# A change to a kernel

A Trainium2 kernel in raw Bass. Each change is traced through the code before it is run; then its result is given, and at the end why.

## The inputs

From the reference program:

~~~python
kernel_name = 'mk_macaron_d1_jaxref_r8_1f7e15'
_drawn_inputs = setup_inputs
def setup_inputs(seed: int=0):
    np.random.seed(seed)
    _w = jnp.asarray
    def _L0_attn_setup():
        import jax, jax.numpy as jnp
        import numpy as np
        from math import log2, floor
        HEADS = 16
        DIM_HEAD = 64
        SCALE = DIM_HEAD ** (-0.5)
        def _get_slopes(heads):
            def pow2_slopes(n):
                start = 2 ** (-2 ** (-(log2(n) - 3)))
                return [start * start ** i for i in range(n)]
            if log2(heads).is_integer():
                return pow2_slopes(heads)
            c = 2 ** floor(log2(heads))
            return pow2_slopes(c) + pow2_slopes(2 * c)[0::2][:heads - c]
        key = jax.random.key(seed)
        k1, k2, k3 = jax.random.split(key, 3)
        b, n, dim = (2, 256, 128)
        inner = HEADS * DIM_HEAD
        x = jax.random.normal(k1, (b, n, dim), dtype=jnp.float32)
        w_qkv = jax.random.normal(k2, (dim, 3 * inner), dtype=jnp.float32) * dim ** (-0.5)
        w_out = jax.random.normal(k3, (inner, dim), dtype=jnp.float32) * inner ** (-0.5)
        b_out = jnp.zeros((dim,), dtype=jnp.float32)
        return {'x': x, 'w_qkv': w_qkv, 'w_out': w_out, 'b_out': b_out}
    _L0_attn_in = _L0_attn_setup()
    def _L0_ffn_setup():
        import jax, jax.numpy as jnp
        import numpy as np
        import math
        BETA = 0.9
        THRESHOLD = 1.0
        NUM_STEPS = 5
        ALPHA = 2.0
        @jax.custom_vjp
        def spike_fn(u):
            return (u > 0).astype(u.dtype)
        def _spike_fwd(u):
            return (spike_fn(u), u)
        def _spike_bwd(u, g):
            s = jnp.pi / 2.0 * ALPHA * u
            return (g * (ALPHA / 2.0) / (1.0 + s * s),)
        spike_fn.defvjp(_spike_fwd, _spike_bwd)
        key = jax.random.key(seed)
        k1, k2, k3 = jax.random.split(key, 3)
        n_embd = 128
        x = jax.random.normal(k1, (4, 256, n_embd), dtype=jnp.float32)
        W_fc = jax.random.normal(k2, (4 * n_embd, n_embd), dtype=jnp.float32) / math.sqrt(n_embd)
        W_proj = jax.random.normal(k3, (n_embd, 4 * n_embd), dtype=jnp.float32) / math.sqrt(4 * n_embd)
        return {'x': x, 'W_fc': W_fc, 'W_proj': W_proj}
    _L0_ffn_in = _L0_ffn_setup()
    _d = {'L0_attn_x': _L0_attn_in['x'], 'L0_attn_w_qkv': _L0_attn_in['w_qkv'], 'L0_attn_w_out': _L0_attn_in['w_out'], 'L0_attn_b_out': _L0_attn_in['b_out'], 'L0_ffn_W_fc': _L0_ffn_in['W_fc'], 'L0_ffn_W_proj': _L0_ffn_in['W_proj']}
    _x0 = _d['L0_attn_x']
    _d['L0_attn_x'] = jax.random.normal(jax.random.fold_in(jax.random.key(seed), 1), (16, 512, 128), dtype=_x0.dtype)
    del _x0
    return _d
def setup_inputs(seed=0):
    import zlib
    import numpy as np
    out = dict(_drawn_inputs(seed))
    spreads = {'L0_attn_b_out': (0.0, 0.1)}
    factors = {}
    for name, (base, spread) in spreads.items():
        noise = np.random.default_rng([zlib.crc32(name.encode()), seed]).standard_normal(out[name].shape)
        drawn = base * np.exp(spread * noise) if base else spread * noise
        out[name] = jnp.asarray(drawn.astype(out[name].dtype))
    for name, factor in factors.items():
        out[name] = (out[name] * factor).astype(out[name].dtype)
    return out
~~~

## The kernel

This version passes the check below. Parts that the changes do not touch are left out, as marked.

~~~python
from contextlib import ExitStack
import concourse.bass as bass
from concourse import mybir
ALU = mybir.AluOpType
ACT = mybir.ActivationFunctionType
F32 = mybir.dt.float32
F32R = mybir.dt.float32r
P = 128
B, N, C = 16, 512, 128
HEADS, DH = 16, 64
F = 4 * C
NT = N // P
FC = F // P
PAIRS = HEADS // 2
INNER = HEADS * DH
SCALE = DH ** -0.5
EPS = 1e-5
BETA, THRESHOLD, STEPS = 0.9, 1.0, 5
SLOPES = [2.0 ** (-0.5 * (h + 1)) for h in range(HEADS)]
MASKED = 3.0e38
TILES = [[(1, 3)], [(1, 2)], [(0, 3)], [(0, 2)], [(1, 1), (0, 1)], [(1, 0), (0, 0)]]
BEATS = len(TILES)
SEG = {hi: n for n, hi in enumerate(x for t in TILES for x in t)}
SEG_TILE = {hi: k for k, t in enumerate(TILES) for hi in t}
WIDTH = [(i + 1) * P for i in range(NT)]
PCOL = [sum(WIDTH[i + 1:]) for i in range(NT)]
# ... lines 27 to 38 stand in the diff
    for t, runs in enumerate(TRUNS):
        col = 0
        for hh, jj in runs:
            if (hh, jj) == (h, j):
# ... lines 43 to 67 stand in the diff
        def sb(name, shape, dt=F32):
            return ctx.enter_context(nc.sbuf_tensor(name, shape, dt))
# ... lines 70 to 77 stand in the diff
                return score_bank[2]
            return (turn_bank + side_bank)[i] if kind[:2] == "fc" else score_bank[i]
        ident = sb("ident", [P, P])
        minus_half = sb("minus_half", [P, NT])
        eps = sb("eps", [P, NT])
        alibi = sb("alibi", [P, HEADS, N])
        wq_hi = sb("wq_hi", [P, INNER], F32R)
        wq_lo = sb("wq_lo", [P, INNER], F32R)
        wk_hi = sb("wk_hi", [P, INNER], F32R)
# ... lines 87 to 93 stand in the diff
        bias = sb("bias", [P, C])
        x_in = sb("x_in", [P, 2, NT, C])
        x1b = sb("x1b", [P, 2, NT, C])
        x1 = sb("x1", [P, NT, C])
        x2 = sb("x2", [P, NT, C])
        x3 = sb("x3", [P, NT, C])
        xn = sb("xn", [P, NT, C])
        stats = sb("stats", [P, 3, NT, 6])
        meanvar = sb("meanvar", [P, 3, NT, 2])
        vareps = sb("vareps", [P, 3, NT])
        rstd = sb("rstd", [P, 3, NT])
# ... lines 105 to 117 left out
        vals = sb("vals", [P, 2, NT, 4 * DH])
        negsc = sb("negsc", [P, 3, N])
        negmax = sb("negmax", [P, 2, 8])
        sums = sb("sums", [P, 2, 8])
# ... lines 122 to 132 stand in the diff
        s_keys = [[sem(f"s_keys_{n}{h}") for h in range(2)] for n in ("even", "odd")]
        s_twice = [[sem(f"s_twice_{n}{h}") for h in range(2)] for n in ("even", "odd")]
        s_xin = [sem("s_xin_even"), sem("s_xin_odd")]
        s_const, s_const0, s_dist0, s_wT = (sem(n) for n in ("s_const", "s_const0", "s_dist0", "s_wT"))
# ... lines 137 to 143 stand in the diff
            {w: sem(f"{n}{w}") for w in (1, 3)} for n in ("s_fc", "s_relu", "s_hid", "s_y", "s_ysb", "s_spk"))
        s_stats, s_mv, s_ve, s_rstd, s_xn, s_xT, s_xhi, s_xlo = (
            {w: sem(f"{n}{w}") for w in (1, 2, 3)}
            for n in ("s_stats", "s_mv", "s_ve", "s_rstd", "s_xn", "s_xT", "s_xhi", "s_xlo"))
# ... lines 148 to 153 stand in the diff
                eng.wait_ge(semaphore, value)
        def tile_no(b, p, k):
            return b * (PAIRS * BEATS) + (p * BEATS + k + 1)
        def turn_no(b, p, t):
            return b * (PAIRS * len(TRUNS)) + (p * len(TRUNS) + t + 1)
        def pair_no(b, p):
            return b * PAIRS + (p + 1)
# ... lines 161 to 166 left out
        def pv_no(b, p, n):
            return b * (PAIRS * NT) + (p * NT + n + 1)
# ... lines 169 to 174 left out
        def before(b, p, back):
            return (b, p - back) if p >= back else (b - 1, p - back + PAIRS)
        def exists(b, p):
            return not isinstance(b, int) or (0 <= b < B)
        def freed(kind, i, b, s):
# ... lines 180 to 184 left out
            if kind in ("t1", "t2", "t3"):
                return s_xlo[int(kind[1])], b + 1
            if kind in ("fc1", "fc3"):
# ... lines 188 to 215 stand in the diff
        def side_at(s, k, offsets):
            s, k = (s, k) if k >= 0 else (s - 1, BEATS - 1)
            return [(n, kind, i, off, s) for n, (ss, kk, kind, i, off) in enumerate(SIDE)
                    if (ss, kk) == (s, k) and off in offsets]
        block = ctx.enter_context(nc.Block())
        @block.sync
        def _(sp):
            xt = x.rearrange("b (t p) c -> b p t c", p=P)
            ot = out.rearrange("b (t p) c -> b p t c", p=P)
            def load_x(b, par):
                wait(sp, s_x1, b - 1)
                sp.dma_start(x_in[:, par, :, :], xt[b] if isinstance(b, int) else
                             xt[bass.ds(b, 1)].rearrange("b p t c -> (b p) t c")).then_inc(s_xin[par], 16)
            def store_x(b):
                wait(sp, s_x3, b + 1)
                sp.dma_start(ot[b] if isinstance(b, int) else
                             ot[bass.ds(b, 1)].rearrange("b p t c -> (b p) t c"), x3[:, :, :]).then_inc(s_stored, 16)
            def place(b, p):
# ... lines 234 to 249 left out
                def top_keys():
                    sp.wait_ge(s_keys[par][1], keys_no(b, p, 1))
                    sp.dma_start(keys[low, par, 0, :].bitcast(F32), k_lo[top, :].bitcast(F32)).then_inc(s_keys[par][0], 16)
# ... lines 253 to 262 left out
            def slots(b, par, last):
                if last >= 2:
                    load_x(b + 2, par)
# ... lines 266 to 279 stand in the diff
                for ahead in range(2):
# ... lines 281 to 286 stand in the diff
                sp.dma_start(ot[B - 1][:, tiles, :], x3[:, tiles, :]).then_inc(s_stored, 16)
            sp.wait_ge(s_stored, 16 * (B + 1))
        @block.tensor
        def _(pe):
# ... lines 291 to 296 left out
            def scores(b, p, k, par):
                first, i = TILES[k][0]
                if i == NT - 1 and (b, p) == (0, 0):
                    pe.wait_ge(s_first[first], 2)
# ... lines 301 to 304 left out
                rows = slice(i * P, (i + 1) * P)
                width = max(WIDTH[i], 2 * P)
                for n, (h, _) in enumerate(TILES[k]):
                    dst = score_bank[k % 3][:, score_col(k, n):score_col(k, n) + width]
                    pe.matmul(dst, q_hi[:, p % 2, h, rows], keys[:, p % 2, h, 0:width], start=True, stop=False)
                    mm = pe.matmul(dst, q_lo[:, p % 2, h, rows], keys[:, p % 2, h, 0:width], start=False, stop=True)
                mm.then_inc(s_scores, 1)
            def turn(b, p, t):
                pe.wait_ge(s_norm, tile_no(b, p, TNEEDS[t]))
                n = len(TRUNS) * p + t
                bb, pp = before(b, p, 1)
                prev = turn_no(b, p, t - 2)
                wait(pe, s_turned_out, prev)
                col = 0
                for h, j in TRUNS[t]:
                    for i in range(j, NT):
                        mm = pe.transpose(turn_bank[n % 2][:, col:col + P],
# ... lines 322 to 337 stand in the diff
                mm.then_inc(s_pv, 1)
            def qk_tile(dst, kind, b, p, par):
# ... lines 340 to 345 left out
            def v_tile(dst, q, i, par):
                for n in range(2):
                    rows = slice((2 * i + n) * P, (2 * i + n + 1) * P)
                    cols = slice(q * 4 * DH, (q + 1) * 4 * DH)
                    mm = product3(dst[:, n * 4 * DH:(n + 1) * 4 * DH], xa_hi[:, par, rows], xa_lo[:, par, rows],
                                  wv_hi[:, cols], wv_lo[:, cols])
                mm.then_inc(s_v, 1)
            def norm_turn(dst, w, b):
                pe.wait_ge(s_xn[w], b + 1)
                for t in range(NT):
                    mm = pe.transpose(dst[:, t * P:(t + 1) * P], xn[:, t, :], ident[:, :])
                mm.then_inc(s_xT[w], 1)
            def fc_tile(dst, w, i, b):
                if i == 0:
                    pe.wait_ge(s_xhi[w], b + 1)
                rows = slice(i * P, (i + 1) * P)
                product3(dst, wfc_hi[:, rows], wfc_lo[:, rows], xf_hi[:, :], xf_lo[:, :],
                         (s_xlo[w], b + 1) if i == 0 else None).then_inc(s_fc[w], 1)
            def y_tile(dst, w, half, b):
                for i in range(FC):
                    pe.wait_ge(s_hid[w], b * FC + (i + 1))
                    for t in range(2):
                        rows = slice((2 * half + t) * P, (2 * half + t + 1) * P)
# ... lines 369 to 386 stand in the diff
                dst = (bank or side_bank[n % 2])[:, :]
                b, par = b + off, (par + off) % 2
                if kind in "qk":
                    qk_tile(dst, kind, b, (s + 1) % PAIRS, par)
                elif kind == "v":
                    v_tile(dst, s // 2, i, par)
                elif kind in ("t1", "t2", "t3"):
                    norm_turn(dst, int(kind[1]), b)
                elif kind in ("fc1", "fc3"):
# ... lines 396 to 421 stand in the diff
            def chain(b, names):
                for n, (s, _, kind, i, off) in enumerate(SIDE):
                    if kind in names:
                        side(n, kind, i, 0, b, s, b % 2, None, end_bank(kind, i))
            def head():
                pe.wait_ge(s_const, 2)
                for ready, raw, bank in ((s_wfc, fc_raw, score_bank[0]), (s_wproj, proj_raw, score_bank[1])):
                    pe.wait_ge(ready, 16)
                    for m in range(FC):
                        mm = pe.transpose(bank[:, m * P:(m + 1) * P], raw[:, m * P:(m + 1) * P], ident[:, :])
                    mm.then_inc(s_wT, 1)
# ... lines 433 to 450 left out
                             (s_xlo[2], 1) if m == 0 else None).then_inc(s_dup, 1)
                pe.wait_ge(s_wvlo, 1)
# ... lines 453 to 481 stand in the diff
                chain(b, ("fc3", "y3"))
            run(pe, slot, head, tail)
        @block.vector
        def _(dve):
            def bias_wait(b, p, k):
                dve.wait_ge(s_scores, tile_no(b, p, k))
            def bias_max(b, p, k):
                col = 0
                for n, (h, i) in enumerate(TILES[k]):
                    src = score_bank[k % 3][:, score_col(k, n):score_col(k, n) + WIDTH[i]]
# ... lines 492 to 495 left out
                ins.then_inc(s_biased, 1)
            def recip(b, p, k):
                dve.wait_ge(s_exp, tile_no(b, p, k))
# ... lines 499 to 504 left out
            def aggregate(w, b):
# ... lines 506 to 508 left out
            def normalise(w, src, b):
# ... lines 510 to 522 left out
            spike_ops = 3 * (STEPS - 1) + 1
            def spike_step(w, b, n, half=None):
                cols, made, base = slice(0, N), s_spk[w], (b - 1 if w == 1 else b) * spike_ops
                if half is not None:
                    cols = slice(half * N // 2, (half + 1) * N // 2)
                    made, base = s_spk_half[half], (0 if w == 1 else spike_ops)
                if n < 2:
                    dve.wait_ge(s_ysb[w], b * 2 + (1 if half == 0 else 2))
                else:
                    dve.wait_ge(made, base + (n if n % 3 != 1 else n - 1))
                mem, sign, fires = (ysb, 1.0, ALU.is_gt) if n < 3 else (negmem, -1.0, ALU.is_lt)
                if n == 0:
                    ins = dve.tensor_scalar(spikes[:, cols], mem[:, cols], THRESHOLD, None, fires)
                elif n % 3 == 0:
                    ins = dve.scalar_tensor_tensor(out=spikes[:, cols], in0=mem[:, cols], scalar=sign * THRESHOLD, in1=spikes[:, cols],
                                                   op0=fires, op1=ALU.add)
                elif n % 3 == 1:
                    ins = dve.scalar_tensor_tensor(out=drive[:, cols], in0=mem[:, cols], scalar=sign * BETA, in1=ysb[:, cols],
                                                   op0=ALU.mult, op1=ALU.add)
                else:
                    ins = dve.scalar_tensor_tensor(out=negmem[:, cols], in0=mem[:, cols], scalar=sign * THRESHOLD, in1=drive[:, cols],
                                                   op0=fires, op1=ALU.subtract)
                ins.then_inc(made, 1)
# ... lines 546 to 549 left out
            def block_by_halves(dst, src, w, b, done):
                def finish(half):
                    tiles = slice(half * NT // 2, (half + 1) * NT // 2)
                    dve.wait_ge(s_spk_half[half], spike_ops * (1 if w == 1 else 2))
                    dve.scalar_tensor_tensor(
                        out=dst[:, tiles, :], in0=spikes[:, half * N // 2:(half + 1) * N // 2].rearrange("p (t c) -> p t c", c=C),
                        scalar=0.5 / STEPS, in1=src[:, tiles, :], op0=ALU.mult,
                        op1=ALU.add).then_inc(s_block_half if half == 0 else done, 1)
# ... lines 558 to 568 left out
            def stats2(b, par):
                dve.wait_ge(s_x1, b + 1)
# ... lines 571 to 587 stand in the diff
                    p = (s + 1) % PAIRS
                    dve.wait_ge(s_qhi, qk_no(b, p))
                    dve.tensor_tensor(q_lo[:, p % 2, 0, :], src, q_hi[:, p % 2, 0, :].bitcast(F32), ALU.subtract).then_inc(s_qlo, 1)
                elif kind == "k":
                    p = (s + 1) % PAIRS
                    dve.wait_ge(s_khi, qk_no(b, p))
                    bb, pp = before(b, p, 1)
                    for h in range(2):
                        wait(dve, s_keys[pp % 2][h], keys_no(bb, pp, h))
                    dve.tensor_tensor(k_lo[:, :], src, keys[:, p % 2, 0, :].bitcast(F32), ALU.subtract).then_inc(s_klo, 1)
                elif kind in ("t1", "t2", "t3"):
                    w = int(kind[1])
# ... lines 600 to 608 stand in the diff
                        dve.wait_ge(s_xin[npar], (nb - npar) * 8 + 16)
                        stats_of(1, x_in[:, npar, :, :], nb)
                    if (s, k) == LN1["normalise"]:
                        normalise(1, x_in[:, npar, :, :], nb)
# ... lines 613 to 619 left out
                    if (s, k) == LN2["normalise"]:
                        normalise(2, x1, nb)
                if -1 in offsets:
                    if (s, k) == LN3["stats"]:
# ... lines 624 to 634 stand in the diff
                    for at, w, off in AGGREGATE:
                        if at == (s, k) and off in offsets:
                            dve.wait_ge(s_stats[w], b + off + 1)
                    if exists(b, s):
                        bias_wait(b, s, k)
                    last = (b, s, k - 2) if k >= 2 else (*before(b, s, 1), BEATS + k - 2)
                    if exists(*last[:2]):
                        recip(*last)
                    if exists(b, s):
                        bias_max(b, s, k)
                    for at, w, off in AGGREGATE:
# ... lines 646 to 651 stand in the diff
                return [n for n, x in enumerate(SIDE) if x[2:4] == (kind, i)][0]
            def head():
                dve.wait_ge(s_xin[0], 16)
                stats_of(1, x_in[:, 0, :, :], 0)
                dve.wait_ge(s_stats[1], 1)
                aggregate(1, 0)
                dve.wait_ge(s_wfc_hi, 1)
                dve.tensor_tensor(wfc_lo[:, :], score_bank[0][:, :], wfc_hi[:, :].bitcast(F32), ALU.subtract).then_inc(s_wfc_lo, 1)
# ... lines 660 to 664 left out
                def weights_low(m, hi, lo):
                    dve.wait_ge(s_whi, m + 1)
                    dve.scalar_tensor_tensor(out=lo[:, :], in0=w_raw[:, m * INNER:(m + 1) * INNER], scalar=-SCALE if m == 0 else 1.0,
                                             in1=hi[:, :].bitcast(F32), op0=ALU.mult, op1=ALU.subtract).then_inc(s_wlo, 1)
# ... lines 669 to 675 left out
                dve.wait_ge(s_stats[2], 1)
# ... lines 677 to 681 left out
                for m, (h, kind) in enumerate(FIRST):
                    dve.wait_ge(s_dup_hi, m + 1)
                    bank = first_bank[m]
                    if kind == "q":
                        ins = dve.tensor_tensor(q_lo[:, 0, h, :], bank[:, :], q_hi[:, 0, h, :].bitcast(F32), ALU.subtract)
                    else:
                        ins = dve.tensor_tensor(keys[DH:P, 0, h, :], bank[DH:P, :], keys[DH:P, 0, h, :].bitcast(F32), ALU.subtract)
                    ins.then_inc(s_first[h], 1)
                dve.wait_ge(s_alibi, 1)
            def tail():
# ... lines 692 to 704 stand in the diff
                low_half(number("t3"), "t3", 0, b, 0, b % 2, end_bank("t3", 0))
                for i in range(FC):
                    dve.wait_ge(s_relu[3], b * FC + (i + 1))
                    dve.tensor_tensor(hid[:, i, :], hid[:, i, :], hid[:, i, :], ALU.mult).then_inc(s_hid[3], 1)
                wait(dve, s_stored, b * 16)
                block_by_halves(x3[:, :, :], x2[:, :, :], 3, b, s_x3)
            run(dve, slot, head, tail)
        @block.scalar
# ... lines 713 to 718 stand in the diff
                col = 0
                for h, i in TILES[k]:
# ... lines 721 to 723 left out
                                         accum_out=sums[:, p % 2, seg:seg + 1])
                    col += WIDTH[i]
# ... lines 726 to 739 stand in the diff
                    p = (s + 1) % PAIRS
                    dst, made, done = (q_hi, s_q, s_qhi) if kind == "q" else (keys, s_k, s_khi)
                    act.wait_ge(made, qk_no(b, p))
                    act.copy(dst[:, p % 2, 0, :], src).then_inc(done, 1)
                elif kind == "v":
                    q = s // 2
                    act.wait_ge(s_v, v_no(b, q, i))
                    wait(act, s_pv, pv_no(b, 2 * q - 3, NT - 1))
                    act.copy(vals[:, q % 2, 2 * i:2 * i + 2, :], src.rearrange("p (t n) -> p t n", t=2)).then_inc(s_vals, 1)
                elif kind in ("t1", "t2", "t3"):
# ... lines 750 to 752 left out
                    if w == 1:
                        wait(act, s_fc[3], (b - 2) * FC)
                    if w == 3:
                        wait(act, s_fc[1], (b + 2) * FC + FC if not isinstance(b, int) else (min(b + 2, B - 1) + 1) * FC)
                    act.copy(hi, src).then_inc(s_xhi[w], 1)
                elif kind in ("fc1", "fc3"):
                    w = int(kind[2])
                    act.wait_ge(s_fc[w], b * FC + (i + 1))
                    if i == 0:
                        if w == 1:
                            wait(act, s_y[3], (b - 2) * 2)
                        else:
                            wait(act, s_y[1], (b + 3 if not isinstance(b, int) else min(b + 3, B)) * 2)
                    act.activation(hid[:, i, :], src, ACT.Relu).then_inc(s_relu[w], 1)
                elif kind in ("y1", "y3"):
                    w = int(kind[1])
                    act.wait_ge(s_y[w], b * 2 + (i + 1))
                    if w == 1:
                        wait(act, s_x3, b - 2)
# ... lines 772 to 779 stand in the diff
                                high_half(n, kind, i, b + off, ss, (par + off) % 2)
                        elif part == "T":
# ... lines 782 to 789 stand in the diff
                for n, (s, _, kind, i, off) in enumerate(SIDE):
                    if kind in names:
                        high_half(n, kind, i, b, s, b % 2, end_bank(kind, i))
            def head():
                act.wait_ge(s_wT, 1)
                act.copy(wfc_hi[:, :], score_bank[0][:, :]).then_inc(s_wfc_hi, 1)
                act.wait_ge(s_wT, 2)
                act.copy(wproj[:, :, :].rearrange("p t c -> p (t c)"), score_bank[1][:, :]).then_inc(s_wproj_out, 1)
# ... lines 798 to 802 left out
                chain(0, ("t1", "fc1", "y1"))
                act.wait_ge(s_wqkv, 16)
                act.mul(wq_hi[:, :], w_raw[:, 0:INNER], -SCALE).then_inc(s_whi, 1)
# ... lines 806 to 811 stand in the diff
                for h in range(HEADS):
# ... lines 813 to 827 left out
                act.wait_ge(s_wvlo, 1)
# ... lines 829 to 838 stand in the diff
        def _(pool):
            def norm(b, p, k):
                pool.wait_ge(s_rsum, tile_no(b, p, k))
# ... lines 842 to 849 left out
            def inverse_std(w, b):
                pool.wait_ge(s_mv[w], b + 1)
                pool.tensor_tensor(vareps[:, w - 1, :], meanvar[:, w - 1, :, 1], eps[:, :], ALU.add).then_inc(s_ve[w], 1)
                pool.wait_ge(s_ve[w], b + 1)
                pool.tensor_tensor(rstd[:, w - 1, :], vareps[:, w - 1, :], minus_half[:, :], ALU.pow).then_inc(s_rstd[w], 1)
            def slot(b, s, par, offsets):
                for k in range(BEATS):
                    for at, w, off in ((LN1["rstd"], 1, 1), (LN3["rstd"], 3, -1), (LN2["rstd"], 2, 1)):
                        if at == (s, k) and off in offsets:
                            inverse_std(w, b + off)
                    last = (b, s, k - 2) if k >= 2 else (*before(b, s, 1), BEATS + k - 2)
                    if exists(*last[:2]):
                        norm(*last)
                    for n, kind, i, off, _ in side_at(s, k - 1, offsets):
                        if kind in ("fc1", "fc3"):
                            square(int(kind[2]), i, b + off)
            def head():
                pool.memset(ident[:, :], 0.0).then_inc(s_const0, 1)
# ... lines 868 to 875 left out
                pool.affine_select(out=dist, in_=dist, compare_op=ALU.is_ge, fill=MASKED, base=N - P,
                                   pattern=[[-1, N]], channel_multiplier=1).then_inc(s_const, 1)
                pool.wait_ge(s_const, 1)
                inverse_std(1, 0)
                inverse_std(2, 0)
# ... lines 881 to 886 stand in the diff
                                   bias[:, :].rearrange("p (t c) -> p t c", t=1).to_broadcast([P, NT, C]), ALU.add).then_inc(s_x1b, 1)
            def tail():
                for k in range(BEATS - 2, BEATS):
# ... lines 890 to 912 left out
~~~

## The check

Each version is built for the chip and then run in the instruction-level simulator with its race detector on. The run must end, and the outputs must be finite and agree with the reference within bounds. A version can fail by a data race, a semaphore race, a deadlock, NaN or inf, wrong values, a read of memory that it has not written, or a refusal by the build. The simulator fills memory that was never written with NaN and refuses most reads of bytes that still belong to an earlier tile.

## Change 1, to the kernel above

~~~diff
--- before.py
+++ after.py
@@ -27,12 +27,12 @@
 PHEAD = sum(WIDTH)
 TRUNS = [[(1, 2), (0, 2)], [(1, 1), (1, 3)], [(0, 1), (0, 3)], [(1, 0)], [(0, 0)]]
 TNEEDS = [max(SEG_TILE[h, i] for h, j in runs for i in range(j, NT)) for runs in TRUNS]
-TRING = 8
+TRING = 10
 TBEAT = [[1, 2, 4, 5, 5]] * PAIRS
-ATTBEAT = [4] * PAIRS
-PVBEAT = [4] * PAIRS
-PEORDER = [["DPT", "TPD", "TDP", "PTD", "TPD", "PTD"]] * PAIRS
-ACTORDER = [["STAE"] * BEATS] * PAIRS
+ACCBEAT = [6, 5, 6, 6, 6, 6, 6, 5]
+OUTEV = (2, 0)
+PEORDER = [["ADT", "TAD", "TDA", "ATD", "TDA", "ATD"]] * PAIRS
+ACTORDER = [["STE"] * BEATS] * PAIRS
 PVORDER = [0, 1, 2, 3]
 PVLAST = [max(PVORDER.index(j) for _, j in runs) for runs in TRUNS]
 def place_of(h, j):
@@ -43,25 +43,27 @@
                 return t, col
             col += (NT - jj) * P
 SIDE = [
-    (0, 1, "k", 0, 0), (0, 1, "q", 0, 0), (0, 4, "v", 0, 0), (0, 4, "t1", 0, 1), (0, 5, "v", 1, 0),
-    (1, 0, "fc1", 0, 1), (1, 1, "k", 0, 0), (1, 2, "q", 0, 0), (1, 4, "fc1", 1, 1), (1, 4, "fc1", 2, 1),
-    (1, 5, "out", 0, -1),
-    (2, 0, "out", 1, -1), (2, 0, "fc1", 3, 1), (2, 2, "y1", 0, 1), (2, 3, "q", 0, 0), (2, 3, "k", 0, 0),
-    (2, 4, "y1", 1, 1), (2, 4, "out", 2, -1), (2, 5, "v", 0, 0),
-    (3, 0, "q", 0, 0), (3, 1, "out", 3, -1), (3, 2, "k", 0, 0), (3, 4, "v", 1, 0),
-    (4, 0, "k", 0, 0), (4, 0, "q", 0, 0), (4, 3, "t3", 0, -1), (4, 4, "v", 0, 0), (4, 4, "fc3", 0, -1),
-    (4, 5, "v", 1, 0),
-    (5, 0, "q", 0, 0), (5, 1, "k", 0, 0), (5, 3, "fc3", 1, -1), (5, 4, "fc3", 2, -1), (5, 4, "fc3", 3, -1),
-    (6, 0, "k", 0, 0), (6, 1, "y3", 0, -1), (6, 1, "y3", 1, -1), (6, 1, "q", 0, 0), (6, 3, "t2", 0, 1),
-    (6, 5, "v", 0, 0),
-    (7, 0, "v", 1, 0), (7, 1, "q", 0, 1), (7, 2, "k", 0, 1),
+    (0, 1, "k", 0, 0), (0, 1, "q", 0, 0), (0, 3, "pv", 0, 0), (0, 4, "v", 0, 0), (0, 4, "t1", 0, 1),
+    (0, 5, "v", 1, 0),
+    (1, 0, "fc1", 0, 1), (1, 1, "k", 0, 0), (1, 2, "q", 0, 0), (1, 3, "pv", 0, 0), (1, 4, "fc1", 1, 1),
+    (1, 4, "fc1", 2, 1),
+    (2, 0, "fc1", 3, 1), (2, 1, "ot", 0, -1), (2, 2, "y1", 0, 1), (2, 3, "q", 0, 0), (2, 3, "k", 0, 0),
+    (2, 4, "pv", 0, 0), (2, 4, "y1", 1, 1), (2, 5, "v", 0, 0),
+    (3, 0, "q", 0, 0), (3, 1, "t3", 0, -1), (3, 2, "k", 0, 0), (3, 3, "pv", 0, 0), (3, 4, "v", 1, 0),
+    (4, 0, "k", 0, 0), (4, 0, "q", 0, 0), (4, 2, "fc3", 0, -1), (4, 3, "pv", 0, 0), (4, 4, "v", 0, 0),
+    (4, 4, "fc3", 1, -1), (4, 5, "v", 1, 0),
+    (5, 0, "q", 0, 0), (5, 1, "k", 0, 0), (5, 2, "fc3", 2, -1), (5, 3, "pv", 0, 0), (5, 4, "fc3", 3, -1),
+    (6, 0, "k", 0, 0), (6, 1, "y3", 0, -1), (6, 1, "q", 0, 0), (6, 2, "y3", 1, -1), (6, 3, "pv", 0, 0),
+    (6, 3, "t2", 0, 1), (6, 5, "v", 0, 0),
+    (7, 0, "v", 1, 0), (7, 1, "q", 0, 1), (7, 2, "k", 0, 1), (7, 3, "pv", 0, 0),
 ]
 FIRST = [(1, "q"), (1, "k"), (0, "q"), (0, "k")]
+STORE = 2
 SPIKE1 = [(2, 5), (2, 5), (3, 0), (3, 1), (3, 4), (3, 4), (4, 4), (4, 4), (4, 4), (4, 4), (5, 0), (5, 3), (5, 4), (5, 4)]
 SPIKE3 = [(6, 3), (6, 3), (6, 3), (6, 5), (6, 5), (7, 0), (7, 1), (7, 1), (7, 2), (7, 3), (7, 3), (7, 5), (7, 5), (7, 5)]
 LN1 = dict(stats=(0, 1), aggregate=(0, 2), rstd=(0, 3), normalise=(0, 3))
 LN2 = dict(stats=(5, 4), aggregate=(6, 0), rstd=(6, 1), normalise=(6, 1))
-LN3 = dict(stats=(3, 2), aggregate=(3, 3), rstd=(3, 4), normalise=(3, 4))
+LN3 = dict(stats=(2, 4), aggregate=(2, 5), rstd=(2, 5), normalise=(3, 0))
 def macaron_kernel(nc: bass.Bass, x, w_qkv, w_out, b_out, w_fc, w_proj, out):
     ctx = ExitStack()
     with ctx:
@@ -70,8 +72,7 @@
         def sem(name):
             return ctx.enter_context(nc.semaphore(name))
         banks = [ctx.enter_context(nc.psum_tensor(f"bank{i}", [P, 512], F32)) for i in range(8)]
-        score_bank, turn_bank, pv_bank, side_bank = banks[0:3], banks[3:5], banks[5], banks[6:8]
-        last_out_bank = side_bank + score_bank[0:2]
+        score_bank, turn_bank, out_bank, side_bank = banks[0:3], banks[3:5], banks[5], banks[6:8]
         first_bank = turn_bank + side_bank
         def end_bank(kind, i):
             if kind[0] == "t":
@@ -87,7 +88,8 @@
         wk_lo = sb("wk_lo", [P, INNER], F32R)
         wv_hi = sb("wv_hi", [P, INNER], F32R)
         wv_lo = sb("wv_lo", [P, INNER], F32R)
-        wo = sb("wo", [P, PAIRS, C])
+        wo_hi = sb("wo_hi", [P, PAIRS, C], F32R)
+        wo_lo = sb("wo_lo", [P, PAIRS, C], F32R)
         wfc_hi = sb("wfc_hi", [P, F], F32R)
         wfc_lo = sb("wfc_lo", [P, F], F32R)
         wproj = sb("wproj", [P, FC, C])
@@ -122,11 +124,14 @@
         rsum = sb("rsum", [P, 2, 8])
         prob = sb("prob", [P, 2, 2, PHEAD])
         probT = sb("probT", [P, TRING, N])
-        attT = sb("attT", [P, PAIRS + 2, N])
+        att_hi = sb("att_hi", [P, 2, N], F32R)
+        att_lo = sb("att_lo", [P, 2, N], F32R)
+        outT = sb("outT", [P, N])
         twice_view = queries[:, 1, :, :, :].rearrange("p h l n -> p (h l n)")
         def weights_twice(kind, low, h):
             return (("qk".index(kind) * 2 + low) * 2 + h) * P
         w_raw = prob[:, :, :, :].rearrange("p a h n -> p (a h n)")[:, 0:3 * INNER]
+        wo_raw = prob[:, :, :, :].rearrange("p a h n -> p (a h n)")[:, 3 * INNER:4 * INNER]
         dist = probT[:, 5, :]
         fc_raw, proj_raw = probT[:, 0, :], probT[:, 1, :]
         s_wfc, s_wproj, s_wqkv, s_wo, s_stored = (sem(n) for n in ("s_wfc", "s_wproj", "s_wqkv", "s_wo", "s_stored"))
@@ -137,7 +142,7 @@
         s_wfc_hi, s_wfc_lo, s_wproj_out, s_whi, s_wlo, s_alibi = (
             sem(n) for n in ("s_wfc_hi", "s_wfc_lo", "s_wproj_out", "s_whi", "s_wlo", "s_alibi"))
         s_scores, s_biased, s_exp, s_rsum, s_norm = (sem(n) for n in ("s_scores", "s_biased", "s_exp", "s_rsum", "s_norm"))
-        s_turned, s_turned_out, s_pv, s_att = (sem(n) for n in ("s_turned", "s_turned_out", "s_pv", "s_att"))
+        s_turned, s_turned_out, s_pv, s_att, s_attlo = (sem(n) for n in ("s_turned", "s_turned_out", "s_pv", "s_att", "s_attlo"))
         s_q, s_qhi, s_qlo, s_k, s_khi, s_klo, s_v, s_vals = (
             sem(n) for n in ("s_q", "s_qhi", "s_qlo", "s_k", "s_khi", "s_klo", "s_v", "s_vals"))
         s_fc, s_relu, s_hid, s_y, s_ysb, s_spk = (
@@ -148,6 +153,7 @@
         s_spk_half = [sem("s_spk_first"), sem("s_spk_second")]
         s_block_half = sem("s_block_half")
         s_wvlo, s_wtwice, s_dup, s_dup_hi, s_first = sem("s_wvlo"), sem("s_wtwice"), sem("s_dup"), sem("s_dup_hi"), [sem("s_first0"), sem("s_first1")]
+        s_acc, s_outT, s_wohi, s_wolo = (sem(n) for n in ("s_acc", "s_outT", "s_wohi", "s_wolo"))
         s_out, s_x1, s_x1b, s_x2, s_x3 = (sem(n) for n in ("s_out", "s_x1", "s_x1b", "s_x2", "s_x3"))
         def wait(eng, semaphore, value):
             if not isinstance(value, int) or value > 0:
@@ -188,28 +194,25 @@
                 return s_relu[int(kind[2])], b * FC + (i + 1)
             if kind in ("y1", "y3"):
                 return s_ysb[int(kind[1])], b * 2 + (i + 1)
-            return s_x2, b * NT + (i + 1)
+            if kind == "pv":
+                bb, pp = before(b, s, 2)
+                return s_attlo, pair_no(bb, pp)
+            return s_x2, b + 1
         def last_user(n, b, offsets):
             for m in range(n - 1, -1, -1):
                 s, _, kind, i, off = SIDE[m]
-                if m % 2 == n % 2 and off in offsets:
+                if m % 2 == n % 2 and off in offsets and (kind != "pv" or exists(*before(b, s, 2))):
                     return freed(kind, i, b + off, s)
             m = len(SIDE) - 1 - (len(SIDE) - 1 - n) % 2
             s, _, kind, i, off = SIDE[m]
-            assert kind in "qk"
+            if b == 0:
+                return s_first[0], 2
             return freed(kind, i, b - 1 + off, s)
-        def att_at(p, par):
-            return PAIRS + p if p < 2 and par else p
         def run(eng, slot, head, tail):
             head()
-            for s in range(PAIRS):
-                slot(0, s, 0, (0, 1))
-            for b in range(1, B - 1, 2):
-                for ahead in range(2):
-                    for s in range(PAIRS):
-                        slot(b + ahead, s, (1 + ahead) % 2, (-1, 0, 1))
-            for s in range(PAIRS):
-                slot(B - 1, s, (B - 1) % 2, (-1, 0))
+            for b in range(B):
+                for s in range(PAIRS):
+                    slot(b, s, b % 2, tuple(off for off in (-2, -1, 0, 1) if 0 <= b + off < B))
             tail()
         def q_first(p):
             return [kind for s, _, kind, _, _ in SIDE if s == (p - 1) % PAIRS and kind in "qk"] == ["q", "k"]
@@ -266,14 +269,14 @@
                 for s in range(PAIRS):
                     if s < PAIRS - 1 or last >= 1:
                         place(*((b, s + 1) if s < PAIRS - 1 else (b + 1, 0)))
-                if not isinstance(b, int) or b > 0:
-                    store_x(b - 1)
+                    if s == STORE and b > 1:
+                        store_x(b - 2)
             load_x(0, 0)
             sp.dma_start(fc_raw.rearrange("p (t c) -> p t c", c=C), w_fc.rearrange("(t p) c -> p t c", p=P)).then_inc(s_wfc, 16)
             sp.dma_start(proj_raw, w_proj).then_inc(s_wproj, 16)
             sp.dma_start(w_raw, w_qkv).then_inc(s_wqkv, 16)
             sp.dma_start(bias[:, :], b_out.rearrange("(a c) -> a c", a=1).to_broadcast([P, C])).then_inc(s_wo, 16)
-            sp.dma_start(wo[:, :, :], w_out.rearrange("(m p) c -> p m c", p=P)).then_inc(s_wo, 16)
+            sp.dma_start(wo_raw.rearrange("p (m c) -> p m c", c=C), w_out.rearrange("(m p) c -> p m c", p=P)).then_inc(s_wo, 16)
             load_x(1, 1)
             slots(0, 0, 2)
             for b in range(1, B - 3, 2):
@@ -281,6 +284,7 @@
                     slots(b + ahead, (1 + ahead) % 2, 2)
             for b in range(B - 3, B):
                 slots(b, b % 2, min(2, B - 1 - b))
+            store_x(B - 2)
             for half in range(2):
                 tiles = slice(half * NT // 2, (half + 1) * NT // 2)
                 sp.wait_ge(*((s_block_half, 2) if half == 0 else (s_x3, B)))
@@ -322,16 +326,15 @@
                                           prob[:, p % 2, h, PCOL[i] + j * P:PCOL[i] + (j + 1) * P], ident[:, :])
                         col += P
                 mm.then_inc(s_turned, 1)
-            def pv(b, p, j):
+            def pv(bank, b, p, j):
                 tiles = [place_of(h, j) for h in range(2)]
                 pe.wait_ge(s_turned_out, turn_no(b, p, max(t for t, _ in tiles)))
                 if j == PVORDER[0]:
                     pe.wait_ge(s_vals, v_no(b, p // 2, 1))
-                    wait(pe, s_att, pair_no(b, p - 1))
                 for h in range(2):
                     t, col = tiles[h]
                     width = (NT - j) * P
-                    mm = pe.matmul(pv_bank[h * DH:(h + 1) * DH, j * P:N],
+                    mm = pe.matmul(bank[h * DH:(h + 1) * DH, j * P:N],
                                    vals[:, (p // 2) % 2, j, (p % 2) * P + h * DH:(p % 2) * P + (h + 1) * DH],
                                    probT[:, turn_slot(p, t), col:col + width], start=(j == PVORDER[0]),
                                    stop=(j == PVORDER[-1]), skip_group_check=True)
@@ -369,18 +372,20 @@
                         mm = pe.matmul(dst[:, t * C:(t + 1) * C], hid[:, i, rows], wproj[:, i, :],
                                        start=(i == 0 and t == 0), stop=(i == FC - 1), skip_group_check=True)
                 mm.then_inc(s_y[w], 1)
-            def out_tile(dst, t, b, par):
-                pe.wait_ge(s_att, pair_no(b, PAIRS - 1))
-                for m in range(PAIRS):
-                    mm = pe.matmul(dst[:, 0:C], attT[:, att_at(m, par), t * P:(t + 1) * P], wo[:, m, :],
-                                   start=(m == 0), stop=(m == PAIRS - 1))
+            def accumulate(b, p):
+                pe.wait_ge(s_att, pair_no(b, p))
+                if p == 0:
+                    wait(pe, s_outT, b)
+                rows, halves = wo_hi[:, p, :], (att_hi[:, p % 2, :], att_lo[:, p % 2, :])
+                pe.matmul(out_bank[:, :], rows, halves[0], start=(p == 0), stop=False)
+                pe.matmul(out_bank[:, :], wo_lo[:, p, :], halves[0], start=False, stop=False)
+                pe.wait_ge(s_attlo, pair_no(b, p))
+                pe.matmul(out_bank[:, :], rows, halves[1], start=False, stop=(p == PAIRS - 1)).then_inc(s_acc, 1)
+            def out_turn(dst, b):
+                pe.wait_ge(s_outT, b + 1)
+                for t in range(NT):
+                    mm = pe.transpose(dst[:, t * P:(t + 1) * P], outT[:, t * P:(t + 1) * P], ident[:, :])
                 mm.then_inc(s_out, 1)
-            def last_out(t, pairs, par):
-                for m in pairs:
-                    mm = pe.matmul(last_out_bank[t][:, 0:C], attT[:, att_at(m, par), t * P:(t + 1) * P], wo[:, m, :],
-                                   start=(m == 0), stop=(m == PAIRS - 1), skip_group_check=True)
-                if pairs[-1] == PAIRS - 1:
-                    mm.then_inc(s_out, 1)
             def side(n, kind, i, off, b, s, par, last, bank=None):
                 if last:
                     wait(pe, *last)
@@ -396,26 +401,32 @@
                     fc_tile(dst, int(kind[2]), i, b)
                 elif kind in ("y1", "y3"):
                     y_tile(dst, int(kind[1]), i, b)
+                elif kind == "pv":
+                    for j in PVORDER:
+                        pv(bank or side_bank[n % 2], *before(b, s, 2), j)
                 else:
-                    out_tile(dst, i, b, par)
-            def keep_warm(count):
+                    out_turn(dst, b)
+            def keep_warm(count, warm_bank=out_bank):
                 for _ in range(count):
-                    pe.matmul(pv_bank[:, 0:P], ident[:, :], ident[:, :], start=True, stop=True)
+                    pe.matmul(warm_bank[:, 0:P], ident[:, :], ident[:, :], start=True, stop=True)
             def slot(b, s, par, offsets, between=None):
-                t_of, pv_of = before(b, s, 1), before(b, s, 2)
+                t_of = before(b, s, 1)
                 for k in range(BEATS):
                     if exists(b, s):
                         scores(b, s, k, par)
                     for part in PEORDER[s][k]:
-                        if part == "P" and k == PVBEAT[s] and exists(*pv_of):
-                            for j in PVORDER:
-                                pv(*pv_of, j)
+                        if part == "A":
+                            for back in (3, 2):
+                                if ACCBEAT[(s + 2 - back) % PAIRS] == k + BEATS * (back - 2) and exists(*before(b, s, back)):
+                                    accumulate(*before(b, s, back))
                         elif part == "T":
                             for t in range(len(TRUNS)):
                                 if TBEAT[s][t] == k and exists(*t_of):
                                     turn(*t_of, t)
                         elif part == "D":
                             for n, kind, i, off, _ in side_at(s, k, offsets):
+                                if kind == "pv" and not exists(*before(b, s, 2)):
+                                    continue
                                 side(n, kind, i, off, b, s, par, last_user(n, b, offsets))
                     if between:
                         between(k)
@@ -453,29 +464,26 @@
                 pe.wait_ge(s_wo, 32)
                 keep_warm(5)
             def tail():
-                b, par = B - 1, (B - 1) % 2
+                b = B - 1
                 six, seven = (b, PAIRS - 2), (b, PAIRS - 1)
-                for j in PVORDER:
-                    pv(*six, j)
-                turn(*seven, 0)
-                wait(pe, s_biased, tile_no(*seven, BEATS - 1))
                 for n in range(2):
                     wait(pe, *last_user(len(SIDE) - (len(SIDE) - n) % 2, b, (-1, 0)))
-                last_out(0, range(PAIRS - 2), par)
-                turn(*seven, 1)
-                last_out(1, range(PAIRS - 2), par)
-                turn(*seven, 2)
-                turn(*seven, 3)
-                last_out(2, range(PAIRS - 2), par)
-                turn(*seven, 4)
-                last_out(3, range(PAIRS - 2), par)
+                for back in (3,):
+                    if ACCBEAT[PAIRS - 1] >= BEATS:
+                        accumulate(b, PAIRS - 3)
                 for j in PVORDER:
-                    pv(*seven, j)
-                for t in range(NT):
-                    last_out(t, (PAIRS - 2,), par)
-                pe.wait_ge(s_att, pair_no(*seven))
-                for t in range(NT):
-                    last_out(t, (PAIRS - 1,), par)
+                    pv(side_bank[0], *six, j)
+                for t in range(3):
+                    turn(*seven, t)
+                accumulate(*six)
+                for t in range(3, len(TRUNS)):
+                    turn(*seven, t)
+                for j in PVORDER:
+                    pv(side_bank[1], *seven, j)
+                keep_warm(6, score_bank[0])
+                accumulate(*seven)
+                keep_warm(4, score_bank[0])
+                out_turn(turn_bank[0], b)
                 keep_warm(16)
                 chain(b, ("t3",))
                 keep_warm(5)
@@ -571,17 +579,19 @@
                 stats_of(2, x1, b)
                 dve.tensor_tensor(x1b[:, par, :, :], x1[:, :, :],
                                   bias[:, :].rearrange("p (t c) -> p t c", t=1).to_broadcast([P, NT, C]), ALU.add).then_inc(s_x1b, 1)
-            def residual2(src, t, b, par):
-                dve.wait_ge(s_out, b * NT + (t + 1))
-                if t == 0:
-                    dve.wait_ge(s_x1b, b + 1)
-                dve.tensor_tensor(x2[:, t, :], src[:, 0:C], x1b[:, par, t, :], ALU.add).then_inc(s_x2, 1)
+            def residual2(src, b, par):
+                dve.wait_ge(s_out, b + 1)
+                dve.wait_ge(s_x1b, b + 1)
+                dve.tensor_tensor(x2[:, :, :], src.rearrange("p (t c) -> p t c", c=C), x1b[:, par, :, :], ALU.add).then_inc(s_x2, 1)
             def stats3(b):
-                dve.wait_ge(s_x2, b * NT + NT)
+                dve.wait_ge(s_x2, b + 1)
                 stats_of(3, x2, b)
             def finish3(b):
                 wait(dve, s_stored, b * 16)
                 add_spikes(x3[:, :, :], x2[:, :, :], 3, b, s_x3)
+            def attention_low(bank, b, p):
+                dve.wait_ge(s_att, pair_no(b, p))
+                dve.tensor_tensor(att_lo[:, p % 2, :], bank[:, :], att_hi[:, p % 2, :].bitcast(F32), ALU.subtract).then_inc(s_attlo, 1)
             def low_half(n, kind, i, b, s, par, bank=None):
                 src = (bank or side_bank[n % 2])[:, :]
                 if kind == "q":
@@ -600,9 +610,19 @@
                     dve.wait_ge(s_xhi[w], b + 1)
                     hi, lo = (xa_hi[:, par, :], xa_lo[:, par, :]) if w == 2 else (xf_hi[:, :], xf_lo[:, :])
                     dve.tensor_tensor(lo, src, hi.bitcast(F32), ALU.subtract).then_inc(s_xlo[w], 1)
-                elif kind == "out":
-                    residual2(src, i, b, par)
+                elif kind == "ot":
+                    residual2(src, b, par)
+                elif kind == "pv":
+                    attention_low((bank or side_bank[n % 2]), *before(b, s, 2))
+            def third_spikes(b, s, k):
+                for n in range(spike_ops):
+                    if (s, k) == SPIKE3[n]:
+                        spike_step(3, b, n)
+                if (s, k) == SPIKE3[spike_ops]:
+                    finish3(b)
             def steps(b, s, k, par, offsets):
+                if -2 in offsets:
+                    third_spikes(b - 2, s + PAIRS, k)
                 if 1 in offsets:
                     nb, npar = b + 1, 1 - par
                     if (s, k) == LN1["stats"]:
@@ -624,11 +644,7 @@
                         stats3(b - 1)
                     if (s, k) == LN3["normalise"]:
                         normalise(3, x2, b - 1)
-                    for n in range(spike_ops):
-                        if (s, k) == SPIKE3[n]:
-                            spike_step(3, b - 1, n)
-                    if (s, k) == SPIKE3[spike_ops]:
-                        finish3(b - 1)
+                    third_spikes(b - 1, s, k)
             AGGREGATE = [(LN1["aggregate"], 1, 1), (LN3["aggregate"], 3, -1), (LN2["aggregate"], 2, 1)]
             def slot(b, s, par, offsets):
                 for k in range(BEATS):
@@ -646,6 +662,8 @@
                         if at == (s, k) and off in offsets:
                             aggregate(w, b + off)
                     for n, kind, i, off, ss in side_at(s, k - 1, offsets):
+                        if kind == "pv" and not exists(*before(b, ss, 2)):
+                            continue
                         low_half(n, kind, i, b + off, ss, (par + off) % 2)
                     steps(b, s, k, par, offsets)
             def number(kind, i=0):
@@ -692,13 +710,13 @@
                 b = B - 1
                 for k in range(BEATS - 2, BEATS):
                     recip(b, PAIRS - 1, k)
-                for t in range(NT):
-                    residual2(last_out_bank[t], t, b, b % 2)
-                    if t > 0:
-                        dve.wait_ge(s_x2, b * NT + t)
-                        dve.bn_stats(stats[:, 2, t - 1, :], x2[:, t - 1, :])
-                dve.wait_ge(s_x2, b * NT + NT)
-                dve.bn_stats(stats[:, 2, NT - 1, :], x2[:, NT - 1, :]).then_inc(s_stats[3], 1)
+                for s in range(2):
+                    for k in range(BEATS):
+                        third_spikes(b - 1, s + PAIRS, k)
+                attention_low(side_bank[0], b, PAIRS - 2)
+                attention_low(side_bank[1], b, PAIRS - 1)
+                residual2(turn_bank[0][:, :], b, b % 2)
+                stats3(b)
                 dve.wait_ge(s_stats[3], b + 1)
                 aggregate(3, b)
                 normalise(3, x2, b)
@@ -713,6 +731,8 @@
         def _(act):
             def exps(b, p, k):
                 act.wait_ge(s_biased, tile_no(b, p, k))
+                if (b, p, k) == (0, 1, 0):
+                    act.wait_ge(s_wolo, 1)
                 if k == 0:
                     bb, pp = before(b, p, 2)
                     wait(act, s_turned, turn_no(bb, pp, len(TRUNS) - 1))
@@ -726,14 +746,18 @@
                 ins.then_inc(s_exp, 1)
             def turned_out(b, p, t):
                 act.wait_ge(s_turned, turn_no(b, p, t))
-                bb, pp = before(b, p, 2 if t < 3 else 1)
-                wait(act, s_pv, pv_no(bb, pp, PVLAST[t + 2 if t < 3 else t - 3]))
+                bb, pp = before(b, p, 2)
+                wait(act, s_pv, pv_no(bb, pp, PVLAST[t]))
                 act.copy(probT[:, turn_slot(p, t), :], turn_bank[(len(TRUNS) * p + t) % 2][:, :]).then_inc(s_turned_out, 1)
-            def att_out(b, p, par):
+            def att_out(bank, b, p):
                 act.wait_ge(s_pv, pv_no(b, p, NT - 1))
-                if p == 2:
-                    wait(act, s_out, b * NT)
-                act.copy(attT[:, att_at(p, par), :], pv_bank[:, :]).then_inc(s_att, 1)
+                back, q = before(b, p, 2)
+                wait(act, s_acc, pair_no(back, q))
+                act.copy(att_hi[:, p % 2, :], bank[:, :]).then_inc(s_att, 1)
+            def out_copy(b):
+                act.wait_ge(s_acc, pair_no(b, PAIRS - 1))
+                wait(act, s_out, b)
+                act.copy(outT[:, :], out_bank[:, :]).then_inc(s_outT, 1)
             def high_half(n, kind, i, b, s, par, bank=None):
                 src = (bank or side_bank[n % 2])[:, :]
                 if kind in "qk":
@@ -772,8 +796,12 @@
                     else:
                         wait(act, s_x1, b + 3 if not isinstance(b, int) else min(b + 3, B))
                     act.copy(ysb[:, i * 2 * C:(i + 1) * 2 * C], src[:, 0:2 * C]).then_inc(s_ysb[w], 1)
+                elif kind == "pv" and exists(*before(b, s, 2)):
+                    att_out((bank or side_bank[n % 2]), *before(b, s, 2))
             def slot(b, s, par, offsets):
                 for k in range(BEATS):
+                    if (s, k) == OUTEV and b > 0:
+                        out_copy(b - 1)
                     for part in ACTORDER[s][k]:
                         if part == "S":
                             for n, kind, i, off, ss in side_at(s, k - 1, offsets):
@@ -782,8 +810,6 @@
                             for t in range(len(TRUNS)):
                                 if TBEAT[s][t] == k and exists(*before(b, s, 1)):
                                     turned_out(*before(b, s, 1), t)
-                        elif part == "A" and k == ATTBEAT[s] and exists(*before(b, s, 2)):
-                            att_out(*before(b, s, 2), par if s >= 2 else 1 - par)
                         elif part == "E" and exists(b, s):
                             exps(b, s, k)
             def chain(b, names):
@@ -806,6 +832,8 @@
                 act.copy(wk_hi[:, :], w_raw[:, INNER:2 * INNER]).then_inc(s_whi, 1)
                 act.copy(wv_hi[:, :], w_raw[:, 2 * INNER:3 * INNER]).then_inc(s_whi, 1)
                 act.wait_ge(s_const, 3)
+                act.wait_ge(s_wo, 32)
+                act.copy(wo_hi[:, :, :].rearrange("p m c -> p (m c)"), wo_raw).then_inc(s_wohi, 1)
                 act.wait_ge(s_whi, 3)
                 copy_twice("q", 0, wq_hi)
                 copy_twice("k", 0, wk_hi)
@@ -829,10 +857,12 @@
             def tail():
                 b = B - 1
                 turned_out(b, PAIRS - 1, 0)
-                att_out(b, PAIRS - 2, b % 2)
-                for t in range(1, len(TRUNS)):
+                turned_out(b, PAIRS - 1, 1)
+                att_out(side_bank[0], b, PAIRS - 2)
+                for t in range(2, len(TRUNS)):
                     turned_out(b, PAIRS - 1, t)
-                att_out(b, PAIRS - 1, b % 2)
+                att_out(side_bank[1], b, PAIRS - 1)
+                out_copy(b)
                 chain(b, ("t3", "fc3", "y3"))
             run(act, slot, head, tail)
         @block.gpsimd
@@ -881,6 +911,9 @@
                 pool.wait_ge(s_xn[2], 1)
                 pool.wait_ge(s_whi, 3)
                 pool.tensor_tensor(wv_lo[:, :], w_raw[:, 2 * INNER:3 * INNER], wv_hi[:, :].bitcast(F32), ALU.subtract).then_inc(s_wvlo, 1)
+                pool.wait_ge(s_wohi, 1)
+                pool.tensor_tensor(wo_lo[:, :, :].rearrange("p m c -> p (m c)"), wo_raw,
+                                   wo_hi[:, :, :].rearrange("p m c -> p (m c)").bitcast(F32), ALU.subtract).then_inc(s_wolo, 1)
                 pool.wait_ge(s_wo, 32)
                 pool.wait_ge(s_x1, 1)
                 pool.tensor_tensor(x1b[:, 0, :, :], x1[:, :, :],
~~~

### Trace

1. The diff in order.
   - TRING 8→10, ACCBEAT and OUTEV are new, and PEORDER and ACTORDER change.
   - SIDE gains "pv" and "ot", loses "out", and moves t3/fc3/y3. LN3 is earlier.
   - pv_bank becomes out_bank, and last_out_bank goes.
   - wo splits into wo_hi/wo_lo. attT is replaced by att_hi/att_lo/outT. wo_raw aliases prob.
   - s_attlo, s_acc, s_outT, s_wohi and s_wolo are added.
   - freed/last_user know pv, and run() covers offsets -2..1.
   - SP: store_x(b-2) at s==2.
   - PE: pv goes to a side bank; accumulate and out_turn are added; the tail is new.
   - DVE: residual2 handles a whole batch, attention_low is added, s_x2 counts once per batch.
   - ACT: att_out is rewritten, out_copy is new, turned_out waits change, exps waits s_wolo.
   - Pool: wo_lo.

2. Space per partition: wo +4096 B, probT +4096, attT −20480, att_hi/att_lo +8192, outT +2048. The net is −2048 B, so it shrinks.

3. wo_raw is `[3 * INNER:4 * INNER]` = columns 3072..4095 of the 2·2·1280 = 5120 in prob. That lies in parity 1, which starts at 2560. Does an exp overwrite it before wo_lo is made? Pair 1 is the first to write parity 1, and `if (b, p, k) == (0, 1, 0): act.wait_ge(s_wolo, 1)` precedes it. Pool's wo_lo waits `s_wohi`, and ACT's wo_hi waits `s_wo` at 32 (two DMAs, the full count). Pool's head needs nothing from slots, so this wait ends. PE has no direct wait on wo_hi/wo_lo, but s_att for pair 0 is raised in slot 2, after ACT waited s_wolo in slot 1. That chain reaches PE through `pe.wait_ge(s_att, ...)`.

4. The probT ring: two pairs × 5 turns = 10 slots, and 40 turns a batch is a multiple of 10. Turn t of pair p reuses the slot of turn t of p−2; `before(b, p, 2)` with `PVLAST[t]` waits for that. pv of p−2 is issued in slot p, turned_out of p in slot p+1, so there is no cycle. dist in slot 5 is first overwritten by pair 1, as with ring 8.

5. SIDE has 48 entries. Side-bank reuse: pv entries are n = 2, 9, 17, 23, 28, 35, 41, 47.
   - For b=0, s<2 the pv is skipped on PE, ACT and DVE, and last_user skips it too.
   - The fallback is reached only by n=0 and n=1. For b=0 it is `s_first[0], 2`, matching the h=0 products that used side_bank. For b>0 it is entry 46 (k of b) and entry 47 (s_attlo for (b−1,5)).
   - Tight case (1,4): n=11 waits n=9's s_attlo. ACT does att_out in its "S" at (1,4), DVE attention_low at (1,4); both need only scores(1,4), which PE issued first.
   - (2,4): n=17 waits n=15 (s_qlo, DVE (2,4)); n=19 at (2,5) waits n=17, freed at DVE (2,5). No loop.

6. Accumulation order. ACCBEAT[s] serves pair s−2. Pair 6 lands at (1,0), pair 7 at (1,5), then pairs 0..4 at k=0 of slots 3..7, and pair 5 at (7,5). Beats 0 and 5 both carry "A" in PEORDER. Pair 0 starts out_bank after `wait(pe, s_outT, b)`; out_copy(b−1) runs at (2,0) after `s_acc` of pair 7. Only pair 0's first matmul has start, over all 512 columns, so nothing clears its has_written bits midway; the Trainium skill's PSUM page makes that the danger of a second first_mm in a bank. keep_warm on out_bank occurs only in the head and after out_turn.

7. att_hi/att_lo parity p%2: att_out waits s_acc of p−2, whose last matmul reads both. attention_low waits s_att, hence follows that too. ACT and DVE read the pv bank one after the other, never together. outT is rewritten only after `wait(act, s_out, b)`. Shapes: wo_hi[:, p, :] as stationary gives [C, N]; four 128-column transposes give [n, C], matching `p (t c)`.

8. x2, x3 and stores: ot at (2,1) writes x2 at DVE (2,2); finish3 for the older batch ended at (7,5) of the slot before. store_x(b−2) waits s_x3 ≥ b−1, reached there. finish3(b−1) waits s_stored ≥ 16(b−1), met by the store in slot 2. The last batch: store_x(14), then two halves, 17 × 16 in all, as `16 * (B + 1)` asks. third_spikes with s+8 matches nothing in SPIKE3, so it is idle.

9. LN3: stats (2,4), aggregate and rstd both at (2,5). Can Pool's wait on s_mv stall DVE? Pool holds back norm(2,3) meanwhile; DVE at (2,5) needs s_exp(2,3) and scores(2,5), whose bank was freed by beat 2. The inner lines of bias_max are left out, but no printed line ties them to that norm. normalise at (3,0), t3 at (3,1), and xf_hi waits fc1 of batch b+1 (count 4(b+2)), finished at (2,0). fc3 i=0 waits s_y[1], complete at (2,4). y3 at (6,1),(6,2) waits s_x1 ≥ b+2, given at (5,4). SPIKE3 starts (6,3), where ACT copies y3's second half first.

10. vals: q=1's copy waits pv of pair 7 of b−1 (slot 1), q=2 waits pair 1 (slot 3). Both precede their copies.

11. Tail: `len(SIDE) - (len(SIDE) - n) % 2` gives 48 and 47. For n=1 the search starts at 46, so entry 47 (pv of pair 5, side_bank[1]) is not covered. Is pv(seven) into side_bank[1] unordered with attention_low of pair 5? accumulate(5) at (7,5) already waited its s_attlo on PE, since ACCBEAT[7] = 5. Closed. Entry 44 covers side_bank[0], as 45 and 46 have off 1 and do not run. out_turn into turn_bank[0]: turn 3 of pair 7 (38, even) was copied out, because pv(seven) waits turn 4's copy. keep_warm in score_bank[0] follows turn 4, which waits s_norm for the last tile, so DVE has read that bank. ACT's order (turns 0, 1, att_out six, then 2..4) matches PE's waits.

12. No printed line yields a fault. The riskiest access is pv(seven) into side_bank[1] in the tail, closed by `pe.wait_ge(s_attlo, pair_no(b, p))` in accumulate of pair 5. What remains is risk in the unprinted lines of bias_max and normalise. The forecast is a pass.

Verdict before the run: it passes the check (chance of passing: 82 in 100).

### Result

The version passed the check.

## Why change 1 passed

A near version deadlocked:

~~~text
DeadlockException: Deadlock detected!
simulate(): machine quiescent with 17 timeline(s) still parked — deadlock:
  core 0 I-15517: parked on SemWait { wait: SyncWait { sync_type: semaphore, id: 125, ant_name: Some("s_scores"), wait_mode: sem_ge_imm, wait_value: Some(65), wait_reg: None }, receive_overhead_ns: 11 }
  core 0 I-174: parked on SemWait { wait: SyncWait { sync_type: semaphore, id: 137, ant_name: Some("s_qlo"), wait_mode: sem_ge_imm, wait_value: Some(11), wait_reg: None }, receive_overhead_ns: 0 }
[cut]
~~~

From that version to this one (the hunks that bear on the fault; 3 others are left out):

~~~diff
--- before.py
+++ after.py
@@ -44,18 +44,17 @@
             col += (NT - jj) * P
 SIDE = [
-    (0, 1, "k", 0, 0), (0, 1, "q", 0, 0), (0, 4, "v", 0, 0), (0, 4, "t1", 0, 1), (0, 4, "pv", 0, 0),
+    (0, 1, "k", 0, 0), (0, 1, "q", 0, 0), (0, 3, "pv", 0, 0), (0, 4, "v", 0, 0), (0, 4, "t1", 0, 1),
     (0, 5, "v", 1, 0),
-    (1, 0, "fc1", 0, 1), (1, 1, "k", 0, 0), (1, 2, "q", 0, 0), (1, 4, "fc1", 1, 1), (1, 4, "fc1", 2, 1),
-    (1, 4, "pv", 0, 0),
-    (2, 0, "fc1", 3, 1), (2, 2, "y1", 0, 1), (2, 3, "q", 0, 0), (2, 3, "k", 0, 0), (2, 3, "ot", 0, -1),
-    (2, 4, "y1", 1, 1), (2, 4, "pv", 0, 0), (2, 5, "v", 0, 0),
-    (3, 0, "q", 0, 0), (3, 1, "t3", 0, -1), (3, 2, "k", 0, 0), (3, 4, "v", 1, 0), (3, 4, "pv", 0, 0),
-    (4, 0, "k", 0, 0), (4, 0, "q", 0, 0), (4, 4, "v", 0, 0), (4, 4, "fc3", 0, -1), (4, 4, "pv", 0, 0),
-    (4, 5, "v", 1, 0),
-    (5, 0, "q", 0, 0), (5, 1, "k", 0, 0), (5, 3, "fc3", 1, -1), (5, 4, "fc3", 2, -1), (5, 4, "fc3", 3, -1),
-    (5, 4, "pv", 0, 0),
-    (6, 0, "k", 0, 0), (6, 1, "y3", 0, -1), (6, 1, "y3", 1, -1), (6, 1, "q", 0, 0), (6, 3, "t2", 0, 1),
-    (6, 4, "pv", 0, 0), (6, 5, "v", 0, 0),
-    (7, 0, "v", 1, 0), (7, 1, "pv", 0, 0), (7, 1, "q", 0, 1), (7, 2, "k", 0, 1),
+    (1, 0, "fc1", 0, 1), (1, 1, "k", 0, 0), (1, 2, "q", 0, 0), (1, 3, "pv", 0, 0), (1, 4, "fc1", 1, 1),
+    (1, 4, "fc1", 2, 1),
+    (2, 0, "fc1", 3, 1), (2, 1, "ot", 0, -1), (2, 2, "y1", 0, 1), (2, 3, "q", 0, 0), (2, 3, "k", 0, 0),
+    (2, 4, "pv", 0, 0), (2, 4, "y1", 1, 1), (2, 5, "v", 0, 0),
+    (3, 0, "q", 0, 0), (3, 1, "t3", 0, -1), (3, 2, "k", 0, 0), (3, 3, "pv", 0, 0), (3, 4, "v", 1, 0),
+    (4, 0, "k", 0, 0), (4, 0, "q", 0, 0), (4, 2, "fc3", 0, -1), (4, 3, "pv", 0, 0), (4, 4, "v", 0, 0),
+    (4, 4, "fc3", 1, -1), (4, 5, "v", 1, 0),
+    (5, 0, "q", 0, 0), (5, 1, "k", 0, 0), (5, 2, "fc3", 2, -1), (5, 3, "pv", 0, 0), (5, 4, "fc3", 3, -1),
+    (6, 0, "k", 0, 0), (6, 1, "y3", 0, -1), (6, 1, "q", 0, 0), (6, 2, "y3", 1, -1), (6, 3, "pv", 0, 0),
+    (6, 3, "t2", 0, 1), (6, 5, "v", 0, 0),
+    (7, 0, "v", 1, 0), (7, 1, "q", 0, 1), (7, 2, "k", 0, 1), (7, 3, "pv", 0, 0),
 ]
 FIRST = [(1, "q"), (1, "k"), (0, "q"), (0, "k")]
~~~

The change could most easily have broken in the side-bank schedule. Side job n uses `side_bank[n % 2]`, and `last_user` makes the tensor queue wait until job n−2 has been drained. A q or k job is freed by the vector engine one beat later (`side_at(s, k - 1, offsets)`), after `bias_wait(b, s, k)`. So a third job in one beat hangs if the first is q or k: the next scores stand behind it on the tensor queue.

The near version has this: `(2, 3, "q", 0, 0), (2, 3, "k", 0, 0), (2, 3, "ot", 0, -1)` are entries 14, 15 and 16. `ot` waits for entry 14's `s_qlo`. The vector engine reaches that low half only after the scores of beat 4. Value 65 of `s_scores` is tile (1, 2, 4) by `tile_no`. Value 11 of `s_qlo` is likely the q for pair 3 of batch 1; `qk_no` is left out. Batch 0 escapes because `ot` has offset −1.

Here `(2, 1, "ot", 0, -1)` stands ahead, and no beat holds more than two side jobs. Job n−2 therefore lies in an earlier beat, and the scores its drain needs are already issued. The rule follows from the code's queue order; the message shows the two waits.

The trace in hindsight. The forecast was right. Step 5 decided it: it set a few tight bank waits against the scores already issued, including "n=17 waits n=15 (s_qlo, DVE (2,4))", the same kind of wait that hung the near version. It did not say that no beat holds three side jobs, nor test entry 13, the `ot` itself. Two details are false, without harm to the forecast. Step 7 says that the last matmul of an accumulate reads both halves: it reads only `halves[1]`, which is `att_lo`, and the two matmuls before it on the tensor queue read `att_hi`, so the wait on `s_acc` still covers both. Step 8 puts the older `finish3` at (7,5) "of the slot before": it is (7,5) of the batch before. The other steps hold against the printed lines. Several steps, among them 3, 4, 5 and 9, rest partly on left-out lines, such as the rest of the Pool head, `turn_slot`, lines of `freed` and the body of `bias_max`. The pass settles the doubt about `bias_max` and `normalise` for this simulator run; it shows nothing about a chip. Step 12 named a tail access as the riskiest, while the near run shows that the side schedule was the delicate place.

To carry over. When jobs are moved in a static schedule over two alternating PSUM banks, check for each job that the drain of the job two places earlier needs nothing the tensor queue issues later, above all when three jobs share one beat.
